# A change to a kernel

A Trainium2 kernel in raw Bass. Each change is traced through the code before it is run; then its result is given, and at the end why.

## The inputs

From the reference program:

~~~python
kernel_name = 'mk_adaln_d1_jaxref_r8_700f6c'
~~~

The reference program's inputs, by name, type and shape:

~~~text
L0_attn_hidden_states: float32 [4, 1024, 128]
L0_attn_Wqkv: float32 [384, 128]
L0_attn_bqkv: float32 [384]
L0_attn_Wd: float32 [128, 128]
L0_attn_bd: float32 [128]
L0_ffn_Wq: float32 [512, 128]
L0_ffn_keys: float32 [4, 128, 2, 64]
L0_ffn_down_embed: float32 [2048, 128]
L0_ffn_up_embed: float32 [2048, 128]
L0_ffn_Wg: float32 [512, 128]
L0_ffn_Wu: float32 [512, 128]
L0_ffn_Wd: float32 [128, 512]
L0_c: float32 [4, 128]
L0_wmod: float32 [128, 768]
~~~

## The kernel

This version passes the check below. Parts that the changes do not touch are left out, as marked.

~~~python
import concourse.bass as bass
from concourse import mybir
from contextlib import ExitStack
F32 = mybir.dt.float32
BF16 = mybir.dt.bfloat16
U32 = mybir.dt.uint32
ALU = mybir.AluOpType
ACT = mybir.ActivationFunctionType
AX = mybir.AxisListType
B, S, D = 4, 1024, 128
P = 128
NI = S // P
H, HD = 16, 8
G2 = H // 2
SCALE = HD ** -0.5
EPS = 1e-5
INTER, RH, NKEY, NEXP, TOPK = 512, 4, 128, 2048, 8
# ... lines 18 to 20 left out
KR = 48
NCH = NEXP // NKEY
PICKS = RH * TOPK
NT = PICKS
QT = 4
# ... lines 26 to 28 left out
C_ID, C_MASK, C_BONES = 0, P, 2 * P
C_COS = C_BONES + H
C_SIN = C_COS + S
C_DZ = C_SIN + S
C_IOTA = C_DZ + HD + 1
C_GRP = C_IOTA + NKEY
C_ALL = C_GRP + P // NT
def constants():
    import numpy as np
    c = np.zeros((P, C_ALL), np.float32)
    c[:, C_ID:C_ID + P] = np.eye(P)
    c[:, C_MASK:C_MASK + P] = np.triu(np.full((P, P), BIG), 1)
    row = np.arange(P)
    hh, d, g2 = row // 64, row // 8 % 8, row % 8
    c[row, C_BONES + 2 * g2 + hh] = 1.0
    t = np.arange(S, dtype=np.float32)
    cos, sin = np.cos(t), np.sin(t)
    c[:, C_COS:C_COS + S] = np.where(d[:, None] < 2, cos[None], 1.0)
    c[:, C_SIN:C_SIN + S] = np.where(d[:, None] == 0, -sin[None], np.where(d[:, None] == 1, sin[None], 0.0))
    c[:, C_DZ + HD] = 1.0
# ... lines 49 to 51 left out
def adaln_block(nc, x, wqkv, bqkv, wd, bd, wq, keys, down, up, wg, wu, wd2, cc, wmod, cst_in, out):
    ctx = ExitStack()
    with ctx:
        def sb(name, shape, dt=F32, at=ctx):
            return at.enter_context(nc.sbuf_tensor(name, shape, dt))
        def sem(name):
            return ctx.enter_context(nc.semaphore(name))
        def dram(name, shape, dt):
            return nc.dram_tensor(name, shape, dt, kind="Internal").ap()
        qs_d = dram("qs_d", [B, 2, KR, G2, S], BF16)
        ks_d = dram("ks_d", [B, 2, KR, G2, S], BF16)
        ed_d = dram("ed_d", [4, P, G2, 2, P], F32)
        dT_d = dram("dT_d", [P, NCH, D], F32)
        cst = sb("cst", [P, C_ALL])
        mod = sb("mod", [P, B, 6, D])
        wT = sb("wT", [P, 24, D])
# ... lines 68 to 82 stand in the diff
            "xa_ld", "xr_ld", "tab_ld",
            "ac_ready", "at_ps", "at_sb", "y_ps", "h2_ready", "var2", "sd2", "h2T_ps", "h2T_sb", "gu_ps", "sg", "act",
            "mlp_ps", "q_ps", "q_sb", "sim_ps", "sim_red", "sub_ready", "ex_ready",
            "hot_y", "r_ready", "w_ps", "g_ready", "su_ps", "su_sb", "acc_ps", "out_ready", "out_st",
            "dve", "passed_dve", "passed_pe", "passed_pool")
        s = {n: sem(n) for n in names}
        def link(eng, ins, own, count):
            count[0] += 1
            ins.then_inc(own, 1)
            eng.wait_ge(own, count[0])
        def run(parts):
            for _ in parts:
                pass
        def wait_alone(eng, what, value, passed):
            eng.wait_ge(s[what], value)
            eng.sem_inc(s[passed], 1)
        att = ExitStack()
        kall = sb("kall", [P, B, G2, S], BF16, at=att)
        ldg = sb("ldg", [P, B, NI, H], at=att)
        identb = sb("identb", [P, P], BF16, at=att)
        maskb = sb("maskb", [P, P], BF16, at=att)
        mx = sb("mx", [P, G2, P], BF16, at=att)
        qa = sb("qa", [P, 2, 2, G2, P], BF16, at=att)
        prep = ExitStack()
        xin = sb("xin", [P, B, NI, D], at=prep)
        stage = sb("stage", [P, 5, S], at=prep)
# ... lines 109 to 114 stand in the diff
        sc = sb("sc", [P, B], at=prep)
        scb = sb("scb", [P, B, P], at=prep)
        tmpm = sb("tmpm", [P, B, D], at=prep)
        st = sb("st", [P, NI, 6], at=prep)
        mv = sb("mv", [P, NI, 2], at=prep)
        sd = sb("sd", [P, NI], at=prep)
        rs = sb("rs", [P, NI], at=prep)
        hn = sb("hn", [P, NI, D], at=prep)
        wm = hn[:, 0:6, :].rearrange("p m d -> p (m d)")
        hT = sb("hT", [P, S], at=prep)
        t1, t2, qf, kf, prod = (stage[:, k, :] for k in range(5))
        over = ExitStack()
        dT = sb("dT", [P, NCH, D], at=over)
        over.close()
        qkp = sb("qkp", [P, 2, 3, S], BF16, at=prep)
        prep.close()
        qm = sb("qm", [P, 2, 2, G2, P], BF16, at=att)
        ed = sb("ed", [P, 4, G2, 2, P], at=att)
        et = sb("et", [P, 2, 8, P], at=att)
        mraw = sb("mraw", [P, 2, 2, G2, 2], at=att)
        mfin = sb("mfin", [P, G2, 2], at=att)
        esub = sb("esub", [P, 2, 2, H], at=att)
        es = sb("es", [P, 2, 2, H], at=att)
        rts = sb("rts", [P, 4, P], at=att)
        rsb = sb("rsb", [P, 2, 2, H, HD + 1], at=att)
        rdn = sb("rdn", [P, 2, 2 * H], at=att)
        rdb = sb("rdb", [P, NB], at=att)
        rn = sb("rn", [P, 2, 2, H, HD], at=att)
        rr = sb("rr", [P, 2, H, HD], at=att)
        xb = cst[:, C_COS:C_COS + 2 * NB * NB].rearrange("p (e j i) -> p e j i", e=2, j=NB)
        zb = sb("zb", [P, NB, NB], at=att)
        tb = sb("tb", [P, NB, NB], at=att)
        vt = sb("vt", [P, 2 * H, NB], at=att)
# ... lines 148 to 191 left out
        def block_of(s_):
            return s_ // 2
        def batch(s_, bb):
            return 2 * (s_ % 2) + bb
# ... lines 196 to 202 left out
        for s_ in range(STEPS):
# ... lines 204 to 238 left out
        for s_ in range(STEPS):
# ... lines 240 to 256 left out
        for s_ in range(STEPS):
# ... lines 258 to 292 left out
        at = 0
        for ss in range(STEPS - 1):
            at = max(at, next(g_ for g_ in range(LAST) if (ss, 1) in back_at[g_]) + 1)
            begin_at[at] = ss
            if block_of(ss + 1) <= 2:
                room = first[ss + 1] + len(chunks_of(ss + 1)) - at
                quota = -(-NOPS // room)
            else:
                quota = 3 if block_of(ss + 1) > 3 else 4
# ... lines 302 to 308 left out
            elif block_of(ss + 1) <= 2:
                latest = first[ss + 2] - 1
            else:
                latest = slot(ss + 2, 0, 2 * block_of(ss + 2))
            behind = 1 if block_of(ss + 1) > 2 else 0
            for k in range(7):
                groups_at[min(at + behind + k, latest)].append((ss, k))
        rT = pb[3][:, 0:512].rearrange("p (g n) -> p g n", g=4)
        solver = pb[3][:, 512:1024].rearrange("p (w b h d) -> p w b h d", w=2, b=2, h=H)
        px = solver[:, 0]
        pacc = solver[:, 1]
        def tile_of(c, e):
            at = c if e == 0 else (c + 2) % NC
            return slice(at * NB, (at + 1) * NB)
        def parity(view, e):
            return view.rearrange("p b (g e) d -> p b g e d", e=2)[:, :, :, e, :]
# ... lines 325 to 330 stand in the diff
        def spread_w(q):
            return pb[2][:, (q % 2) * 512:(q % 2) * 512 + 512].rearrange("p (j c g) -> p j c g", g=P // NT, c=NCH)
        def acc(i):
            return pb[3][:, (i % 2) * 512:(i % 2) * 512 + B * D].rearrange("p (b d) -> p b d", b=B)
# ... lines 335 to 350 stand in the diff
            ld(wnat[:, 16:20, :], wd2.rearrange("p (t d) -> p t d", d=P))
            kn = wnat[:, 20:24, :].rearrange("k (q m) (e n) -> k q m e n", q=2, e=2)
# ... lines 353 to 387 stand in the diff
            for s_ in range(STEPS):
                if s_ + 2 < STEPS:
                    sp.wait_ge(s["qm_ready"], 2 * s_ + 2)
                    load_qa(s_ + 2)
                for bb in range(2):
                    sp.wait_ge(s["ed_masked"], 2 * s_ + bb + 1)
                    sp.dma_start(ed_d[edn(s_, bb)], ed[:, edn(s_, bb), :, :, :]).then_inc(s[ed_st[bb]], 16)
                if s_ >= 2:
                    sp.wait_ge(s["z_ready"], s_ - 1)
                for bb in range(2):
                    sp.wait_ge(s[ed_st[bb]], 16 * (s_ + 1))
                    for c in range(NC):
                        sp.dma_start(xb[c * NB + bb * H:c * NB + (bb + 1) * H, s_ % 2, :, :],
                                     ed_d[edn(s_, bb), c * NB:(c + 1) * NB, :, :, c * NB:(c + 1) * NB].rearrange("j g e i -> (g e) j i")
                                     ).then_inc(s[x_ld[s_ % 2]], 16)
            sp.wait_ge(s["e_lg"], CHUNKS)
            for b in range(B):
                sp.dma_start(xs[:, b, 0:1, :], x[b, 0:P].rearrange("(i p) d -> p i d", p=P)).then_inc(s["xa_ld"], 16)
            sp.wait_ge(s["dT_st"], 16)
            sp.dma_start(down_s[:, :, :], dT_d).then_inc(s["tab_ld"], 16)
            sp.dma_start(up_s[:, :, :], up.rearrange("(c p) d -> p c d", p=P)).then_inc(s["tab_ld"], 16)
            for b in range(B):
                sp.dma_start(xs[:, b, 1:NI, :], x[b, P:S].rearrange("(i p) d -> p i d", p=P)).then_inc(s["xr_ld"], 16)
            for i in range(NI):
                sp.wait_ge(s["out_ready"], i + 1)
                sp.dma_start(out[:, i * P:(i + 1) * P, :].rearrange("b p d -> p b d"), xs[:, :, i, :]).then_inc(s["out_st"], 16)
            sp.wait_ge(s["out_st"], 16 * NI)
# ... lines 415 to 428 stand in the diff
                link(g, ins, s["pool_link"], n)
            def clear_inverse(ss):
                if ss:
                    g.wait_ge(s["z_ready"], ss)
                lk(nc.gpsimd.memset(zb[:, :, :], 0.0))
                nc.gpsimd.memset(zb[:, :, :].rearrange("p k i -> p (k i)")[:, 0:NB * NB:NB + 1], 1.0).then_inc(s["zb_ready"], 1)
            def mask(s_, bb):
                wait_alone(g, "exp_done", chunk(s_, bb, 1) + 1, "passed_pool")
                block_ed = ed[:, edn(s_, bb), :, :, :]
                nc.gpsimd.affine_select(out=block_ed, in_=block_ed, compare_op=ALU.is_ge, fill=zero, base=0,
                                        pattern=[[0, G2], [0, 2], [1, P]], channel_multiplier=-1).then_inc(s["ed_masked"], 1)
            def scaled(ss):
# ... lines 441 to 443 left out
                nc.gpsimd.tensor_tensor(xb[:, par, :, :], xb[:, par, :, :], rdb[:, :].unsqueeze(1).broadcast_to([P, NB, NB]), ALU.mult).then_inc(s["xb_ready"], 1)
            def right_side(ss):
                i, pr, par = block_of(ss), ss % 2, ss % 2
                to = rn[:, par, :, :, :]
                g.wait_ge(s["es_ready"], ss + 1)
                if ss >= 2:
                    g.wait_ge(s["px_done"], 4 * (ss - 1))
                lk(nc.gpsimd.tensor_tensor(to, a_all[:, 2 * pr:2 * pr + 2, i, :, 0:HD], es[:, par, :, :].unsqueeze(3).broadcast_to([P, 2, H, HD]), ALU.mult))
                g.wait_ge(s["r_evac"], 2 * ss + 2)
                lk(nc.gpsimd.tensor_tensor(to, to, rsb[:, par, :, :, 0:HD], ALU.add))
                g.wait_ge(s["rd_ready"], ss + 1)
                nc.gpsimd.tensor_tensor(to, to, rdn[:, par, :].rearrange("p (b h) -> p b h", b=2).unsqueeze(3).broadcast_to([P, 2, H, HD]), ALU.mult).then_inc(s["rn_ready"], 1)
            for s_ in range(STEPS):
                mask(s_, 0)
                mask(s_, 1)
                clear_inverse(s_)
                scaled(s_)
# ... lines 461 to 496 stand in the diff
                src = turn_bank("e", k)[:, :].rearrange("p (e k i) -> p e k i", e=2, k=4)
                if n < 2:
                    if n == 0 and s_ >= 2:
                        a.wait_ge(s["acc_done"], 3 * (s_ - 1))
                    dst = ed[:, edn(s_, bb), 4 * n:4 * n + 4, :, :].rearrange("p k e i -> p e k i")
                else:
                    m = off(s_, bb, n)
                    if m >= 2:
                        a.wait_ge(s[used_by[m - 2][0]], used_by[m - 2][1])
                    dst = et[:, m % 2, :, :].rearrange("p (e k) i -> p e k i", e=2)
                nc.scalar.activation(dst, src, ACT.Exp, scale=SCALE).then_inc(s["exp_done"], 1)
            def diagonal_weights(s_):
                a.wait_ge(s["mx_ready"], 2 * s_ + 2)
                if s_ >= 2:
                    a.wait_ge(s["rn_ready"], s_ - 1)
                nc.scalar.activation(es[:, s_ % 2, :, :], esub[:, s_ % 2, :, :], ACT.Exp, scale=SCALE).then_inc(s["es_ready"], 1)
            def sums_out(g_):
                for s_, bb in r_at[g_]:
# ... lines 515 to 517 left out
                    nc.scalar.activation(rts[:, :, :].rearrange("p g n -> p (g n)"), pb[3][:, 0:512], ACT.Copy).then_inc(s["rT_sb"], 1)
            def sums_back(g_):
                for s_, bb in back_at[g_]:
# ... lines 521 to 523 left out
                    nc.scalar.activation(rsb[:, s_ % 2, bb, :, :].rearrange("p h d -> p (h d)"), turn_bank("r", 2 * s_ + bb)[:, 0:H * (HD + 1)], ACT.Copy).then_inc(s["r_evac"], 1)
            def solved(ss, c):
                i, pr = block_of(ss), ss % 2
                rows = slice(c * NB, (c + 1) * NB)
                a.wait_ge(s["px_done"], 4 * ss + c + 1)
                for e in range(2):
                    done = nc.scalar.activation(parity(a_all[rows, 2 * pr:2 * pr + 2, i, :, 0:HD], e), parity(px[tile_of(c, e), :, :, :], e), ACT.Copy)
# ... lines 531 to 535 left out
            def turn_attention(i):
                nc.scalar.activation(ac.rearrange("p b (h d) -> p b h d", d=HD), a_all[:, :, i, :, 0:HD], ACT.Copy).then_inc(s["ac_ready"], 1)
                a.wait_ge(s["at_ps"], i + 1)
                nc.scalar.activation(aT.rearrange("p b n -> p (b n)"), pb[0][:, 0:512], ACT.Copy).then_inc(s["at_sb"], 1)
            def turn_normed(i):
# ... lines 541 to 543 left out
                nc.scalar.activation(h2T[:, :, :].rearrange("p b n -> p (b n)"), pb[0][:, 0:512], ACT.Copy).then_inc(s["h2T_sb"], 1)
# ... lines 545 to 550 left out
            def queries(i):
                for c in range(4):
                    a.wait_ge(s["q_ps"], 4 * i + c + 1)
                    nc.scalar.activation(qT[:, c, :, :].rearrange("p b n -> p (b n)"), pb[0][:, (c % 2) * 512:(c % 2) * 512 + 512], ACT.Copy).then_inc(s["q_sb"], 1)
# ... lines 555 to 557 left out
            def expert_gates(i):
                if i:
                    a.wait_ge(s["acc_ps"], i)
                for c in range(NCH):
                    a.wait_ge(s["su_ps"], NCH * i + c + 1)
# ... lines 563 to 586 left out
            for i in range(NI):
                if i + 1 < NI:
                    turn_normed(i + 1)
                    gates(i + 1)
                    queries(i + 1)
                    expert_gates(i + 1)
                    selection(i + 1)
                if i + 2 < NI:
                    turn_attention(i + 2)
# ... lines 596 to 649 stand in the diff
                if k:
                    if jobs[k - 1][0] == "unit":
                        pe.wait_ge(s["max_red"], units_of[k])
                    else:
                        pe.wait_ge(s["qm_ready"], turns_of[k])
                if kind == "turn":
                    pe.wait_ge(s["mx_ready"], turns_of[k] + 1)
                    for g2 in range(G2):
                        last = mm(pb[0][:, g2 * P:(g2 + 1) * P], mx[:, g2, :], identb[:, :], start=True, stop=True)
                    last.then_inc(s["mT_done"], 1)
                    return
# ... lines 661 to 667 stand in the diff
                last_block = c0 + w == (i + 1) * P
                for m in range(count):
                    for hh in range(2):
                        place = pb[0][:, hh * 512 + m * w:hh * 512 + (m + 1) * w]
                        last = mm(place, qa[64 * hh:64 * hh + KR, par, bb, g0 + m, :], kall[64 * hh:64 * hh + KR, batch(s_, bb), g0 + m, c0:c0 + w],
                                  start=True, stop=not last_block, skip_group_check=True)
                if last_block:
                    for m in range(count):
                        for hh in range(2):
                            last = mm(pb[0][:, hh * 512 + (m + 1) * w - P:hh * 512 + (m + 1) * w], identb[:, :], maskb[:, :], start=False, stop=True, skip_group_check=True)
                last.then_inc(s["max_lg"], 1)
            def scores(which):
                s_, bb, n = chunk_list[which]
                i, par = block_of(s_), s_ % 2
                if n == 0 or n == 2:
                    pe.wait_ge(s["qm_ready"], 2 * s_ + bb + 1)
                bank_free(pe, "e", which)
                to = turn_bank("e", which)
                for k, g2, hh, j in blocks(i, n):
                    last = mm(to[:, k * P:(k + 1) * P], kall[64 * hh:64 * hh + KR + 2, batch(s_, bb), g2, j * P:(j + 1) * P],
                              qm[64 * hh:64 * hh + KR + 2, par, bb, g2, :], start=True, stop=True)
                last.then_inc(s["e_lg"], 1)
            def sums_back(g_):
                for s_, bb in back_at[g_]:
                    pe.wait_ge(s["rT_sb"], 2 * s_ + bb + 1)
                    bank_free(pe, "r", 2 * s_ + bb)
                    to = turn_bank("r", 2 * s_ + bb)[:, 0:H * (HD + 1)].rearrange("p (g q d) -> p g q d", g=4, q=4)
                    for g4 in range(4):
                        last = mm(to[:, g4], rts[:, g4, :], pick, start=True, stop=True)
                    last.then_inc(s["rn_ps"], 1)
            started = set()
            def weighted_sums(g_):
                for s_, bb, n, ends in sums_at[g_]:
                    i = block_of(s_)
# ... lines 702 to 751 left out
            def attention_out(i):
                pe.wait_ge(s["ac_ready"], i + 1)
                if i:
                    pe.wait_ge(s["su_sb"], NCH * i)
# ... lines 756 to 770 left out
            def gates(i, cs=range(4)):
                pe.wait_ge(s["h2T_sb"], i + 1)
                for c in cs:
# ... lines 774 to 776 left out
                    mm(pair(c)[:, 512:1024], wT[:, 12 + c, :], hx, start=True, stop=True).then_inc(s["gu_ps"], 1)
            def queries(i):
                pe.wait_ge(s["act"], 4 * i + 4)
                for c in range(4):
                    if c >= 2:
                        pe.wait_ge(s["q_sb"], 4 * i + c - 1)
                    mm(pb[0][:, (c % 2) * 512:(c % 2) * 512 + 512], wT[:, 4 + c, :], hx, start=True, stop=True).then_inc(s["q_ps"], 1)
# ... lines 784 to 801 left out
            def expert_gates(i):
                pe.wait_ge(s["sim_red"], 4 * i + 4)
                for c in range(NCH):
                    if c >= 2:
                        pe.wait_ge(s["su_sb"], NCH * i + c - 1)
                    mm(pb[0][:, (c % 2) * 512:(c % 2) * 512 + 512], down_s[:, c, :], hx, start=True, stop=True).then_inc(s["su_ps"], 1)
# ... lines 808 to 875 left out
            for i in range(NI):
                more = i + 1 < NI
                run(spread(i, 0))
                if more:
                    turn_normed(i + 1)
                between(spread(i, 1), expert_sum(i, 0))
                if more:
                    gates(i + 1)
                between(spread(i, 2), expert_sum(i, 1))
                if more:
# ... lines 886 to 890 left out
                if more:
# ... lines 892 to 894 left out
                if more:
                    expert_gates(i + 1)
                if i + 2 < NI:
                    attention_out(i + 2)
        @block.vector
        def _(v):
            V = nc.vector
            n = [0]
            def lk(ins):
                link(v, ins, s["dve"], n)
# ... lines 905 to 914 stand in the diff
                bsrc = wrow[0:1, qk * D:(qk + 1) * D].rearrange("p (g e d) -> p e d g", g=G2, e=2)
                for w in range(2):
                    dst = wp[:, 2 * qk + w, :].rearrange("p (e d g) -> p e d g", e=2, g=G2)
                    bdst = brow[0:1, 2 * qk + w, :].rearrange("p (e d g) -> p e d g", e=2, g=G2)
# ... lines 919 to 940 stand in the diff
                lk(V.tensor_scalar(mod[:, :, m, :], mod[:, :, m, :], 0.0, 2.0, ALU.is_ge, ALU.mult))
                lk(V.tensor_scalar(mod[:, :, m, :], mod[:, :, m, :], -1.0, None, ALU.add))
# ... lines 943 to 999 stand in the diff
                if kind == "turn":
                    run(meanwhile)
                    v.wait_ge(s["mT_done"], turns_of[k] + 1)
                    V.tensor_tensor(qm[:, par, bb, :, :].rearrange("p g n -> p (g n)"), qa[:, par, bb, :, :].rearrange("p g n -> p (g n)"), pb[0][:, :],
                                    ALU.add).then_inc(s["qm_ready"], 1)
                    return
                g0, count, c0, w = max_units(s_)[u]
                for _ in range(3):
                    next(meanwhile, None)
                v.wait_ge(s["max_lg"], units_of[k] + 1)
                V.reduce_max(mraw[:, bb, :, g0:g0 + count, c0 // 512], pb[0][:, :].rearrange("p (e n) -> p e n", e=2)[:, :, 0:count * w].rearrange("p e (m n) -> p e m n", n=w),
                             AX.X).then_inc(s["max_red"], 1)
                if u < len(max_units(s_)) - 1:
                    return
                v.wait_ge(s["max_red"], units_of[k] + 1)
# ... lines 1015 to 1020 left out
                if 2 * s_ + bb:
                    v.wait_ge(s["mT_done"], 2 * s_ + bb)
                lk(V.tensor_scalar(mrow[:, :, :, KR], mf, -1.0, None, ALU.mult))
                lk(V.scalar_tensor_tensor(mrow[:, :, :, KR + 1], mf, -1.0, mrow[:, :, :, KR], ALU.mult, ALU.subtract))
                eb = esub[:, par, bb, :].rearrange("p (g e) -> p g e", e=2)
                lb = ldg[:, batch(s_, bb), i, :].rearrange("p (g e) -> p g e", e=2)
                if s_ >= 2:
                    v.wait_ge(s["es_ready"], s_ - 1)
                lk(V.tensor_tensor(eb, lb, mrow[:, :, :, KR], ALU.add))
                V.tensor_tensor(eb, eb, mrow[:, :, :, KR + 1], ALU.add).then_inc(s["mx_ready"], 1)
            def begin_inverse(ss):
# ... lines 1032 to 1038 left out
                v.sem_inc(s["rd_ready"], 1)
                lk(V.transpose(rdb[:, :], rdn[:, par, :]))
                v.wait_ge(s["dve"], n[0])
                v.sem_inc(s["rdb_ready"], 1)
            def inverse(ss):
# ... lines 1044 to 1046 left out
                for j in range(NB - 1):
                    w, u = NB - 1 - j, j + 1
                    v.wait_ge(s["dve"], n[0])
                    V.tensor_tensor(tb[:, 0:u, 0:w], xb[:, par, j:j + 1, u:].broadcast_to([P, u, w]),
                                    zb[:, 0:u, j:j + 1].broadcast_to([P, u, w]), ALU.mult).then_inc(s["dve"], 1)
# ... lines 1052 to 1054 left out
                    V.tensor_tensor(zb[:, 0:u, u:], zb[:, 0:u, u:], tb[:, 0:u, 0:w], ALU.add).then_inc(s["dve"], 1)
# ... lines 1056 to 1062 left out
            def next_rows(ss, c):
# ... lines 1064 to 1069 left out
                V.tensor_tensor(rr[rows, :, :, :], rr[rows, :, :, :], rn[rows, par, :, :, :], ALU.add).then_inc(s["rr_ready"], 1)
            def attention_out(i):
# ... lines 1072 to 1076 left out
                for t in range(B):
                    V.bn_stats(st2[:, t, :], xs[:, t, i, :]).then_inc(s["dve"], 1)
                n[0] += B
                v.wait_ge(s["dve"], n[0])
                for t in range(B):
                    V.bn_aggr(mv2[:, t, :], st2[:, t, :]).then_inc(s["dve"], 1)
                n[0] += B
                v.wait_ge(s["dve"], n[0])
                V.tensor_scalar(rs2[:, :], mv2[:, :, 1], EPS, None, ALU.add).then_inc(s["var2"], 1)
            def normed(i):
                v.wait_ge(s["sd2"], i + 1)
                lk(V.reciprocal(rs2[:, :], sd2[:, :]))
                for t in range(B):
                    V.tensor_scalar(h2[:, t, :], xs[:, t, i, :], mv2[:, t, 0:1], rs2[:, t:t + 1], ALU.subtract, ALU.mult).then_inc(s["dve"], 1)
# ... lines 1091 to 1093 left out
                V.tensor_tensor(h2[:, :, :], h2[:, :, :], mod[:, :, 3, :], ALU.add).then_inc(s["h2_ready"], 1)
            def gates(i):
                for c in range(4):
                    v.wait_ge(s["sg"], 4 * i + c + 1)
                    V.tensor_tensor(hid[:, c, :, :].rearrange("p b n -> p (b n)"), sg[:, c % 2, :], pair(c)[:, 512:1024], ALU.mult).then_inc(s["act"], 1)
# ... lines 1099 to 1115 left out
            def selection(i):
# ... lines 1117 to 1129 left out
                V.tensor_tensor(wsub[:, :, :], scs[:, :, :], scs[:, :, 0:1].broadcast_to([P, TH, TOPK]), ALU.subtract).then_inc(s["sub_ready"], 1)
# ... lines 1131 to 1163 left out
            def one_hots(i, t):
# ... lines 1165 to 1175 left out
                V.tensor_tensor(hoty[:, m % 2, :, :].rearrange("p j (k e) -> p j k e", e=4), iy4[:, mine, :].unsqueeze(2).broadcast_to(keys),
                                iotab[:, :].rearrange("p (k e) -> p k e", e=4).unsqueeze(1).broadcast_to(keys), ALU.is_equal).then_inc(s["hot_y"], 1)
                yield
                for part in range(3):
                    V.tensor_tensor(r4[:, part, m % 2, :, :, :], hotx[:, :, :, :], w4[:, part, mine, :].unsqueeze(2).broadcast_to(shape), ALU.mult).then_inc(s["r_ready"], 1)
                    yield
            def weigh(i, t):
                if t == 0:
                    v.wait_ge(s["su_sb"], NCH * (i + 1))
                for k in range(QT):
                    q = QT * (B * i + t) + k
                    part = su[:, :, t, :].rearrange("p c (g j) -> p c g j", j=NT)[:, :, :, k * (NT // QT):(k + 1) * (NT // QT)]
                    v.wait_ge(s["w_ps"], q + 1)
                    V.tensor_tensor(part, part, spread_w(q).rearrange("p j c g -> p c g j"), ALU.mult).then_inc(s["g_ready"], 1)
# ... lines 1190 to 1195 left out
            def finish(i):
                v.wait_ge(s["acc_ps"], i + 1)
                lk(V.tensor_tensor(tf, acc(i), mod[:, :, 5, :], ALU.mult))
                V.tensor_tensor(xs[:, :, i, :], xs[:, :, i, :], tf, ALU.add).then_inc(s["out_ready"], 1)
# ... lines 1200 to 1248 left out
            for i in range(NI):
                more = i + 1 < NI
# ... lines 1251 to 1282 left out
~~~

## The check

Each version is built for the chip and then run in the instruction-level simulator with its race detector on. The run must end, and the outputs must be finite and agree with the reference within bounds. A version can fail by a data race, a semaphore race, a deadlock, NaN or inf, wrong values, a read of memory that it has not written, or a refusal by the build. The simulator fills memory that was never written with NaN and refuses most reads of bytes that still belong to an earlier tile.

## Change 1, to the kernel above

~~~diff
--- before.py
+++ after.py
@@ -68,15 +68,16 @@
         bdrow = sb("bdrow", [1, 2, D])
         bdp = sb("bdp", [1, 3, D], BF16)
         onesb = sb("onesb", [1, P], BF16)
+        onesk = sb("onesk", [2, S], BF16)
         ones1 = sb("ones1", [1, P])
         a_all = sb("a_all", [P, B, NI, H, HD + 1])
         ident = cst[:, C_ID:C_ID + P]
         pb = [ctx.enter_context(nc.psum_tensor(f"pb{i}", [P, 1024], F32)) for i in range(4)]
         names = (
-            "w_in", "c_ready", "wt_ps", "wt_sb", "silu_c", "scb", "mod_ps", "mod_sb", "setup_dve", "pool_c", "bias_ps",
-            "h_ready", "hT_ps", "hT_sb", "var_ready", "sd_ready", "proj", "rope", "parts", "parts_st", "prod_ready",
+            "w_first", "w_in", "c_ready", "wt_ps", "wt_sb", "silu_c", "scb", "mod_ps", "mod_sb", "setup_dve", "bias_ps", "bcol_sb",
+            "h_ready", "hT_ps", "hT_sb", "var_ready", "sd_ready", "proj", "rope", "parts", "q_st0", "q_st1", "k_st0", "k_st1", "prod_ready",
             "ld_ps", "ld_sb", "v_ps", "v_sb", "dT_st",
-            "ka_ld", "kb_ld", "q_ld0", "q_ld1", "max_lg", "max_red", "mx_ready", "mT_done", "qm_ready", "es_ready",
+            "k1_ld", "ka_ld0", "ka_ld1", "kb_ld", "q_ld0", "q_ld1", "max_lg", "max_red", "mx_ready", "mT_done", "qm_ready", "es_ready",
             "e_lg", "exp_done", "av_done", "ed_masked", "ed_st0", "ed_st1", "x_ld0", "x_ld1",
             "r_done", "rT_sb", "rn_ps", "r_evac",
             "rd_ready", "rdb_ready", "xb_ready", "zb_ready", "pool_link", "rn_ready", "z_ready", "px_done", "acur", "acc_done", "rr_ready",
@@ -109,6 +110,7 @@
         wnat = stage[:, :, :].rearrange("p f (t d) -> p (f t) d", d=D)
         wrow = sb("wrow", [1, 3 * D], at=prep)
         brow = sb("brow", [1, 4, P], at=prep)
+        wvp = sb("wvp", [1, 3, 4, D], BF16, at=prep)
         wp = sb("wp", [P, 4, P], at=prep)
         bcol = sb("bcol", [P, 4], at=prep)
         cT = sb("cT", [P, B], at=prep)
@@ -325,6 +327,8 @@
         pick = ident.rearrange("p (q n) -> p q n", q=4)[:, :, 0:HD + 1]
         q_ld = ("q_ld0", "q_ld1")
         x_ld = ("x_ld0", "x_ld1")
+        parts_st = (("q_st0", "q_st1"), ("k_st0", "k_st1"))
+        ka_ld = ("ka_ld0", "ka_ld1")
         ed_st = ("ed_st0", "ed_st1")
         def edn(s_, bb):
             return 2 * (s_ % 2) + bb
@@ -335,16 +339,21 @@
         def pair(c):
             return pb[1 - c % 2]
         block = ctx.enter_context(nc.Block())
-        NSETUP_IN = [0]
+        setup_in = {"w_first": 0, "w_in": 0}
         @block.sync
         def _(sp):
-            w = s["w_in"]
-            def ld(dst, src):
-                sp.dma_start(dst, src).then_inc(w, 16)
-                NSETUP_IN[0] += 1
-            ld(cst[:, :], cst_in)
-            ld(wnat[:, 0:3, :], wqkv.rearrange("(t p) d -> p t d", p=P))
-            ld(wnat[:, 3, :], wd)
+            def ld(dst, src, group="w_in"):
+                sp.dma_start(dst, src).then_inc(s[group], 16)
+                setup_in[group] += 1
+            with nc.allow_non_contiguous_dma(reason="512 elements"):
+                ld(cT[:, :], cc.rearrange("b k -> k b"), "w_first")
+            ld(cst[:, 0:C_COS], cst_in[:, 0:C_COS], "w_first")
+            ld(wnat[:, 0:3, :], wqkv.rearrange("(t p) d -> p t d", p=P), "w_first")
+            ld(wnat[:, 3, :], wd, "w_first")
+            ld(wm, wmod, "w_first")
+            ld(wrow[:, :], bqkv.rearrange("(a n) -> a n", a=1), "w_first")
+            ld(bdrow[:, 0, :], bd.rearrange("(a n) -> a n", a=1), "w_first")
+            ld(xin[:, 0, :, :], x[0].rearrange("(i p) d -> p i d", p=P), "w_first")
             ld(wnat[:, 4:8, :], wq.rearrange("(t p) d -> p t d", p=P))
             ld(wnat[:, 8:12, :], wg.rearrange("(t p) d -> p t d", p=P))
             ld(wnat[:, 12:16, :], wu.rearrange("(t p) d -> p t d", p=P))
@@ -353,35 +362,39 @@
             for h in range(RH):
                 ld(kn[:, :, h // 2, h % 2, :], keys[h])
             ld(wnat[:, 24:24 + NCH, :], down.rearrange("(c p) d -> p c d", p=P))
-            ld(wrow[:, :], bqkv.rearrange("(a n) -> a n", a=1))
-            ld(bdrow[:, 0, :], bd.rearrange("(a n) -> a n", a=1))
-            with nc.allow_non_contiguous_dma(reason="512 elements"):
-                ld(cT[:, :], cc.rearrange("b k -> k b"))
-            ld(wm, wmod)
-            for b in range(B):
+            ld(cst[:, C_COS:C_ALL], cst_in[:, C_COS:C_ALL])
+            for b in range(1, B):
                 ld(xin[:, b, :, :], x[b].rearrange("(i p) d -> p i d", p=P))
+            sp.wait_ge(s["c_ready"], 2)
+            for hh in range(2):
+                sp.dma_start(kall[64 * hh + KR:64 * hh + KR + 2, :, :, :].rearrange("p b g n -> p (b g) n"),
+                             onesk[:, :].unsqueeze(1).broadcast_to([2, B * G2, S])).then_inc(s["k1_ld"], 16)
             sp.wait_ge(s["wt_sb"], (24 + NCH) // 4)
             sp.dma_start(dT_d, dT[:, :, :]).then_inc(s["dT_st"], 16)
-            sp.sem_inc(s["parts_st"], 16)
-            with sp.Fori(0, B) as b:
+            def load_qa(s_):
+                i = block_of(s_)
+                for bb in range(2):
+                    for hh in range(2):
+                        sp.dma_start(qa[64 * hh:64 * hh + KR, s_ % 2, bb, :, :], qs_d[batch(s_, bb), hh, :, :, i * P:(i + 1) * P]).then_inc(s[q_ld[s_ % 2]], 16)
+            def load_pair(pr):
+                sp.wait_ge(s[parts_st[0][pr]], 16 * 24)
+                load_qa(pr)
+                sp.wait_ge(s[parts_st[1][pr]], 16 * 24)
+                for bb in range(2):
+                    b = batch(pr, bb)
+                    for hh in range(2):
+                        sp.dma_start(kall[64 * hh:64 * hh + KR, b, :, 0:P], ks_d[b, hh, :, :, 0:P]).then_inc(s[ka_ld[pr]], 16)
+            for b in range(B):
                 for qk, dst, order in ((0, qs_d, (0, 0, 1, 1, 0, 2)), (1, ks_d, (0, 1, 0, 1, 2, 0))):
                     sp.wait_ge(s["parts"], 2 * b + qk + 1)
                     for hh in range(2):
                         for r, part in enumerate(order):
                             sp.dma_start(dst[b, hh, r * HD:(r + 1) * HD, :, :].rearrange("d g s -> (d g) s"),
-                                         qkp[64 * hh:64 * hh + 64, qk, part, :]).then_inc(s["parts_st"], 16)
-            sp.wait_ge(s["parts_st"], 16 * 24 * B + 16)
-            sp.wait_ge(s["pool_c"], 1)
-            def load_qa(s_):
-                i = block_of(s_)
-                for bb in range(2):
-                    for hh in range(2):
-                        sp.dma_start(qa[64 * hh:64 * hh + KR, s_ % 2, bb, :, :], qs_d[batch(s_, bb), hh, :, :, i * P:(i + 1) * P]).then_inc(s[q_ld[s_ % 2]], 16)
-            load_qa(0)
-            for b in range(B):
-                for hh in range(2):
-                    sp.dma_start(kall[64 * hh:64 * hh + KR, b, :, 0:P], ks_d[b, hh, :, :, 0:P]).then_inc(s["ka_ld"], 16)
-            load_qa(1)
+                                         qkp[64 * hh:64 * hh + 64, qk, part, :]).then_inc(s[parts_st[qk][b // 2]], 16)
+                    if (b, qk) == (2, 0):
+                        sp.wait_ge(s["c_ready"], 5)
+                        load_pair(0)
+            load_pair(1)
             for b in range(B):
                 for hh in range(2):
                     sp.dma_start(kall[64 * hh:64 * hh + KR, b, :, P:S], ks_d[b, hh, :, :, P:S]).then_inc(s["kb_ld"], 16)
@@ -415,14 +428,10 @@
         @block.gpsimd
         def _(g):
             nc.gpsimd.memset(ones1[:, :], 1.0).then_inc(s["c_ready"], 1)
+            nc.gpsimd.memset(onesk[:, :], 1.0).then_inc(s["c_ready"], 1)
             nc.gpsimd.memset(a_all[:, :, :, :, :], 1.0).then_inc(s["c_ready"], 1)
             nc.gpsimd.memset(mx[:, :, :], 0.0).then_inc(s["c_ready"], 1)
             nc.gpsimd.memset(qa[:, :, :, :, :], 0.0).then_inc(s["c_ready"], 1)
-            for hh in range(2):
-                g.wait_ge(s["c_ready"], 4 + hh)
-                nc.gpsimd.memset(kall[64 * hh + 32:64 * hh + 64, :, :, :], 1.0).then_inc(s["c_ready"], 1)
-            g.wait_ge(s["c_ready"], 6)
-            g.sem_inc(s["pool_c"], 1)
             zero = g.to_reg(0.0)
             n = [0]
             def lk(ins):
@@ -461,36 +470,41 @@
                 right_side(s_)
         @block.scalar
         def _(a):
-            a.wait_ge(s["w_in"], 16 * NSETUP_IN[0])
+            a.wait_ge(s["w_first"], 16 * setup_in["w_first"])
             nc.scalar.activation(sc[:, :], cT[:, :], ACT.Silu).then_inc(s["silu_c"], 1)
-            for n in range((24 + NCH) // 4):
+            def weights_turned(n):
                 a.wait_ge(s["wt_ps"], n + 1)
                 to = wT[:, 4 * n:4 * n + 4, :] if n < 6 else dT[:, 4 * n - 24:4 * n - 20, :]
                 nc.scalar.activation(to, pb[n % 4][:, 0:512].rearrange("p (t d) -> p t d", d=D), ACT.Copy).then_inc(s["wt_sb"], 1)
-            for b in range(B):
-                a.wait_ge(s["mod_ps"], b + 1)
-                nc.scalar.activation(mod[:, b, :, :].rearrange("p m d -> p (m d)"), pb[b][:, 0:768], ACT.Copy).then_inc(s["mod_sb"], 1)
             def deviations(b):
                 a.wait_ge(s["var_ready"], b + 1)
                 nc.scalar.activation(sd[:, :], rs[:, :], ACT.Sqrt).then_inc(s["sd_ready"], 1)
             def turned(b):
                 a.wait_ge(s["hT_ps"], b + 1)
                 nc.scalar.activation(hT[:, :], pb[0][:, :], ACT.Copy).then_inc(s["hT_sb"], 1)
-            def values(b, more):
-                if more:
+            def values(b):
+                a.wait_ge(s["v_ps"], b + 1)
+                nc.scalar.activation(a_all[:, b, :, :, 0:HD].rearrange("p i h d -> p (i h) d"), pb[3][:, :].rearrange("p (m d) -> p m d", d=HD), ACT.Copy).then_inc(s["v_sb"], 1)
+            def diagonal_logits(b):
+                a.wait_ge(s["ld_ps"], b + 1)
+                nc.scalar.activation(ldg[:, b, :, :].rearrange("p i h -> p (i h)"), pb[0][:, 0:NI * H], ACT.Copy).then_inc(s["ld_sb"], 1)
+            weights_turned(0)
+            for b in range(B):
+                a.wait_ge(s["mod_ps"], b + 1)
+                nc.scalar.activation(mod[:, b, :, :].rearrange("p m d -> p (m d)"), pb[b][:, 0:768], ACT.Copy).then_inc(s["mod_sb"], 1)
+            deviations(0)
+            a.wait_ge(s["w_in"], 16 * setup_in["w_in"])
+            for n in range(1, (24 + NCH) // 4):
+                weights_turned(n)
+            a.wait_ge(s["c_ready"], 5)
+            turned(0)
+            for b in range(B):
+                if b + 1 < B:
                     deviations(b + 1)
-                a.wait_ge(s["v_ps"], b + 1)
-                nc.scalar.activation(a_all[:, b, :, :, 0:HD].rearrange("p i h d -> p (i h) d"), pb[0][:, :].rearrange("p (m d) -> p m d", d=HD), ACT.Copy).then_inc(s["v_sb"], 1)
-                if more:
+                values(b)
+                if b + 1 < B:
                     turned(b + 1)
-                a.wait_ge(s["ld_ps"], b + 1)
-                nc.scalar.activation(ldg[:, b, :, :].rearrange("p i h -> p (i h)"), pb[3][:, 0:NI * H], ACT.Copy).then_inc(s["ld_sb"], 1)
-            a.wait_ge(s["c_ready"], 4)
-            deviations(0)
-            turned(0)
-            with a.Fori(0, B - 1) as b:
-                values(b, True)
-            values(B - 1, False)
+                diagonal_logits(b)
             def exponents(k):
                 s_, bb, n = chunk_list[k]
                 a.wait_ge(s["e_lg"], k + 1)
@@ -596,54 +610,75 @@
         @block.tensor
         def _(pe):
             mm = nc.tensor.matmul
-            pe.wait_ge(s["w_in"], 16 * NSETUP_IN[0])
-            for n in range((24 + NCH) // 4):
-                if n >= 4:
-                    pe.wait_ge(s["wt_sb"], n - 3)
+            pe.wait_ge(s["w_first"], 16 * setup_in["w_first"])
+            def turn_weights(n):
                 for t in range(4):
                     last = mm(pb[n % 4][:, t * P:(t + 1) * P], wnat[:, 4 * n + t, :], ident, start=True, stop=True)
                 last.then_inc(s["wt_ps"], 1)
+            turn_weights(0)
             pe.wait_ge(s["scb"], 1)
-            pe.wait_ge(s["wt_sb"], (24 + NCH) // 4)
+            pe.wait_ge(s["wt_sb"], 1)
             for b in range(B):
                 mm(pb[b][:, 0:512], scb[:, b, :], wm[:, 0:512], start=True, stop=True)
                 mm(pb[b][:, 512:768], scb[:, b, :], wm[:, 512:768], start=True, stop=True).then_inc(s["mod_ps"], 1)
-            pe.wait_ge(s["c_ready"], 4)
+            pe.wait_ge(s["w_in"], 16 * setup_in["w_in"])
+            for n in range(1, (24 + NCH) // 4):
+                if n < 4:
+                    pe.wait_ge(s["mod_sb"], n + 1)
+                else:
+                    pe.wait_ge(s["wt_sb"], n - 3)
+                turn_weights(n)
+            pe.wait_ge(s["c_ready"], 5)
             pe.wait_ge(s["setup_dve"], 1)
-            pe.wait_ge(s["mod_sb"], B)
+            pe.wait_ge(s["wt_sb"], (24 + NCH) // 4)
             for n in range(4):
                 last = mm(pb[3][:, n:n + 1], brow[0:1, n, :], ones1[0:1, 0:1], start=True, stop=True)
             last.then_inc(s["bias_ps"], 1)
             def turn(b):
                 pe.wait_ge(s["h_ready"], b + 1)
+                if b >= 2:
+                    pe.wait_ge(s["ld_sb"], b - 1)
                 for t in range(NI):
                     last = mm(pb[0][:, t * P:(t + 1) * P], hn[:, t, :], ident, start=True, stop=True)
                 last.then_inc(s["hT_ps"], 1)
-            def project(b, more):
-                pe.wait_ge(s["hT_sb"], b + 1)
+            def project(b, qk):
+                if qk == 0:
+                    pe.wait_ge(s["hT_sb"], b + 1)
+                if b or qk:
+                    pe.wait_ge(s["rope"], 2 * (2 * b + qk))
+                for w in range(2):
+                    for half in range(2):
+                        last = mm(pb[1 + w][:, half * 512:(half + 1) * 512], wp[:, 2 * qk + w, :], hT[:, half * 512:(half + 1) * 512], start=True, stop=True)
+                last.then_inc(s["proj"], 1)
+            def values(b):
+                if b:
+                    pe.wait_ge(s["v_sb"], b)
+                else:
+                    pe.wait_ge(s["bcol_sb"], 1)
+                for half in range(2):
+                    for part in range(3):
+                        mm(pb[3][:, half * 512:(half + 1) * 512], onesb[0:1, :], wvp[0:1, part, :, :].rearrange("a t d -> a (t d)"), start=part == 0, stop=False, skip_group_check=True)
                 for t in range(NI):
-                    mm(pb[0][:, t * P:(t + 1) * P], hT[:, t * P:(t + 1) * P], wT[:, 2, :], start=True, stop=False)
-                    last = mm(pb[0][:, t * P:(t + 1) * P], ones1[0:1, :], wrow[0:1, 2 * D:3 * D], start=False, stop=True)
+                    last = mm(pb[3][:, t * P:(t + 1) * P], hT[:, t * P:(t + 1) * P], wT[:, 2, :], start=False, stop=True, skip_group_check=True)
                 last.then_inc(s["v_ps"], 1)
-                for qk in range(2):
-                    if qk:
-                        pe.wait_ge(s["rope"], 2 * b + 1)
-                    for w in range(2):
-                        for half in range(2):
-                            last = mm(pb[1 + w][:, half * 512:(half + 1) * 512], wp[:, 2 * qk + w, :], hT[:, half * 512:(half + 1) * 512], start=True, stop=True)
-                    last.then_inc(s["proj"], 1)
-                pe.wait_ge(s["v_sb"], b + 1)
-                if more:
-                    turn(b + 1)
+            def diagonal_logits(b):
+                if b:
+                    pe.wait_ge(s["ld_sb"], b)
                 pe.wait_ge(s["prod_ready"], b + 1)
                 for t in range(NI):
-                    last = mm(pb[3][:, t * H:(t + 1) * H], prod[:, t * P:(t + 1) * P], cst[:, C_BONES:C_BONES + H], start=True, stop=True)
+                    last = mm(pb[0][:, t * H:(t + 1) * H], prod[:, t * P:(t + 1) * P], cst[:, C_BONES:C_BONES + H], start=True, stop=True)
                 last.then_inc(s["ld_ps"], 1)
-                pe.wait_ge(s["ld_sb"], b + 1)
             turn(0)
-            with pe.Fori(0, B - 1) as b:
-                project(b, True)
-            project(B - 1, False)
+            project(0, 0)
+            for b in range(B):
+                values(b)
+                project(b, 1)
+                if b + 1 < B:
+                    turn(b + 1)
+                    project(b + 1, 0)
+                diagonal_logits(b)
+            pe.wait_ge(s["ld_sb"], B)
+            pe.wait_ge(s["rope"], 4 * B)
             def max_job(k):
                 kind, s_, bb, u = jobs[k]
                 i, par = block_of(s_), s_ % 2
@@ -661,7 +696,9 @@
                 if u == 0 and bb == 0:
                     pe.wait_ge(s[q_ld[par]], 64 * (s_ // 2 + 1))
                     if s_ == 0:
-                        pe.wait_ge(s["ka_ld"], 16 * 2 * B)
+                        pe.wait_ge(s["k1_ld"], 32)
+                    if s_ < 2:
+                        pe.wait_ge(s[ka_ld[s_]], 16 * 4)
                     if s_ == 2:
                         pe.wait_ge(s["kb_ld"], 16 * 2 * B)
                 g0, count, c0, w = max_units(s_)[u]
@@ -905,10 +942,34 @@
             def restart():
                 v.sem_clear(s["dve"])
                 n[0] = 0
-            v.wait_ge(s["w_in"], 16 * NSETUP_IN[0])
-            v.wait_ge(s["c_ready"], 4)
-            V.tensor_copy(identb[:, :], ident)
-            lk(V.tensor_copy(maskb[:, :], cst[:, C_MASK:C_MASK + P]))
+            def after(ins):
+                ins.then_inc(s["dve"], 1)
+                n[0] += 1
+            def settled():
+                v.wait_ge(s["dve"], n[0])
+            def statistics(b):
+                for t in range(NI):
+                    after(V.bn_stats(st[:, t, :], xin[:, b, t, :]))
+                settled()
+                for t in range(NI):
+                    after(V.bn_aggr(mv[:, t, :], st[:, t, :]))
+                settled()
+                V.tensor_scalar(rs[:, :], mv[:, :, 1], EPS, None, ALU.add).then_inc(s["var_ready"], 1)
+            def normalise(b):
+                v.wait_ge(s["sd_ready"], b + 1)
+                lk(V.reciprocal(rs[:, :], sd[:, :]))
+                if b:
+                    v.wait_ge(s["hT_ps"], b)
+                for t in range(NI):
+                    after(V.tensor_scalar(hn[:, t, :], xin[:, b, t, :], mv[:, t, 0:1], rs[:, t:t + 1], ALU.subtract, ALU.mult))
+                settled()
+                lk(V.tensor_tensor(hn[:, :, :], hn[:, :, :], mod[:, b, 1:2, :].broadcast_to([P, NI, D]), ALU.mult))
+                V.tensor_tensor(hn[:, :, :], hn[:, :, :], mod[:, b, 0:1, :].broadcast_to([P, NI, D]), ALU.add).then_inc(s["h_ready"], 1)
+            v.wait_ge(s["w_first"], 16 * setup_in["w_first"])
+            after(V.memset(onesb[:, :], 1.0))
+            v.wait_ge(s["silu_c"], 1)
+            V.tensor_copy(scb[:, :, :], sc[:, :].unsqueeze(2).broadcast_to([P, B, P])).then_inc(s["scb"], 1)
+            statistics(0)
             v.wait_ge(s["wt_sb"], 1)
             for qk in range(2):
                 src = wT[:, qk, :].rearrange("p (g e d) -> p e d g", g=G2, e=2)
@@ -919,22 +980,27 @@
                     for dd, ss in ((dst, src), (bdst, bsrc)):
                         for e in range(2):
                             if w == 0:
-                                lk(V.tensor_copy(dd[:, e], ss[:, e]))
+                                after(V.tensor_copy(dd[:, e], ss[:, e]))
                             else:
-                                lk(V.tensor_copy(dd[:, e, 2:8], ss[:, e, 2:8]))
-                                lk(V.tensor_copy(dd[:, e, 0], ss[:, e, 1]))
-                                lk(V.tensor_copy(dd[:, e, 1], ss[:, e, 0]))
-            lk(V.memset(onesb[:, :], 1.0))
+                                after(V.tensor_copy(dd[:, e, 2:8], ss[:, e, 2:8]))
+                                after(V.tensor_copy(dd[:, e, 0], ss[:, e, 1]))
+                                after(V.tensor_copy(dd[:, e, 1], ss[:, e, 0]))
+            settled()
+            vrow = (wrow[0:1, 2 * D:3 * D], wrow[0:1, 0:D])
             for part in range(3):
+                after(V.tensor_copy(wvp[:, part, :, :], vrow[part % 2].unsqueeze(1).broadcast_to([1, 4, D])))
                 lk(V.tensor_copy(bdp[:, part, :], bdrow[:, part % 2, :]))
                 if part < 2:
+                    after(V.tensor_tensor(vrow[(part + 1) % 2], vrow[part % 2], wvp[:, part, 0, :], ALU.subtract))
                     lk(V.tensor_tensor(bdrow[:, (part + 1) % 2, :], bdrow[:, part % 2, :], bdp[:, part, :], ALU.subtract))
             v.sem_inc(s["setup_dve"], 1)
-            v.wait_ge(s["silu_c"], 1)
-            V.tensor_copy(scb[:, :, :], sc[:, :].unsqueeze(2).broadcast_to([P, B, P])).then_inc(s["scb"], 1)
             v.wait_ge(s["mod_sb"], B)
             for m in (1, 4):
-                lk(V.tensor_scalar(mod[:, :, m, :], mod[:, :, m, :], 1.0, None, ALU.add))
+                after(V.tensor_scalar(mod[:, :, m, :], mod[:, :, m, :], 1.0, None, ALU.add))
+            settled()
+            normalise(0)
+            after(V.tensor_copy(identb[:, :], ident))
+            after(V.tensor_copy(maskb[:, :], cst[:, C_MASK:C_MASK + P]))
             for m in (2, 5):
                 lk(V.tensor_scalar(tmpm[:, :, :], mod[:, :, m, :], -1.0, 0.25, ALU.mult, ALU.max))
                 lk(V.tensor_tensor(tmpm[:, :, :], tmpm[:, :, :], mod[:, :, m, :], ALU.max))
@@ -943,57 +1009,36 @@
                 lk(V.tensor_tensor(mod[:, :, m, :], mod[:, :, m, :], tmpm[:, :, :], ALU.mult))
             v.wait_ge(s["bias_ps"], 1)
             lk(V.tensor_copy(bcol[:, :], pb[3][:, 0:4]))
-            def normalise(b, later=True):
-                for t in range(NI):
-                    V.bn_stats(st[:, t, :], xin[:, b, t, :]).then_inc(s["dve"], 1)
-                n[0] += NI
-                v.wait_ge(s["dve"], n[0])
-                for t in range(NI):
-                    V.bn_aggr(mv[:, t, :], st[:, t, :]).then_inc(s["dve"], 1)
-                n[0] += NI
-                v.wait_ge(s["dve"], n[0])
-                V.tensor_scalar(rs[:, :], mv[:, :, 1], EPS, None, ALU.add).then_inc(s["var_ready"], 1)
-                v.wait_ge(s["sd_ready"], b + 1)
-                lk(V.reciprocal(rs[:, :], sd[:, :]))
-                if later:
-                    v.wait_ge(s["hT_ps"], b)
-                for t in range(NI):
-                    V.tensor_scalar(hn[:, t, :], xin[:, b, t, :], mv[:, t, 0:1], rs[:, t:t + 1], ALU.subtract, ALU.mult).then_inc(s["dve"], 1)
-                n[0] += NI
-                v.wait_ge(s["dve"], n[0])
-                lk(V.tensor_tensor(hn[:, :, :], hn[:, :, :], mod[:, b, 1:2, :].broadcast_to([P, NI, D]), ALU.mult))
-                V.tensor_tensor(hn[:, :, :], hn[:, :, :], mod[:, b, 0:1, :].broadcast_to([P, NI, D]), ALU.add).then_inc(s["h_ready"], 1)
-            def rotate_split(b, more):
-                restart()
-                if more:
+            v.sem_inc(s["bcol_sb"], 1)
+            v.wait_ge(s["w_in"], 16 * setup_in["w_in"])
+            v.wait_ge(s["c_ready"], 5)
+            v.wait_ge(s["dT_st"], 16)
+            for b in range(B):
+                if b + 1 < B:
+                    statistics(b + 1)
                     normalise(b + 1)
                 for qk, res in ((0, qf), (1, kf)):
                     v.wait_ge(s["proj"], 2 * b + qk + 1)
-                    V.scalar_tensor_tensor(t1[:, :], pb[1][:, :], bcol[:, 2 * qk:2 * qk + 1], cst[:, C_COS:C_COS + S], ALU.add, ALU.mult).then_inc(s["dve"], 1)
-                    V.scalar_tensor_tensor(t2[:, :], pb[2][:, :], bcol[:, 2 * qk + 1:2 * qk + 2], cst[:, C_SIN:C_SIN + S], ALU.add, ALU.mult).then_inc(s["dve"], 1)
-                    n[0] += 2
-                    v.wait_ge(s["dve"], n[0])
+                    V.scalar_tensor_tensor(t1[:, :], pb[1][:, :], bcol[:, 2 * qk:2 * qk + 1], cst[:, C_COS:C_COS + S], ALU.add, ALU.mult).then_inc(s["rope"], 1)
+                    V.scalar_tensor_tensor(t2[:, :], pb[2][:, :], bcol[:, 2 * qk + 1:2 * qk + 2], cst[:, C_SIN:C_SIN + S], ALU.add, ALU.mult).then_inc(s["rope"], 1)
+                    v.wait_ge(s["rope"], 2 * (2 * b + qk + 1))
                     lk(V.tensor_tensor(res[:, :], t1[:, :], t2[:, :], ALU.add))
-                    v.sem_inc(s["rope"], 1)
-                    if qk == 0:
-                        v.wait_ge(s["parts_st"], 16 * 24 * b + 16)
+                    if b:
+                        v.wait_ge(s[parts_st[qk][(b - 1) // 2]], 16 * 12 * (1 + (b - 1) % 2))
                     lk(V.tensor_copy(qkp[:, qk, 0, :], res[:, :]))
                     lk(V.tensor_tensor(t1[:, :], res[:, :], qkp[:, qk, 0, :], ALU.subtract))
                     lk(V.tensor_copy(qkp[:, qk, 1, :], t1[:, :]))
                     V.tensor_tensor(qkp[:, qk, 2, :], t1[:, :], qkp[:, qk, 1, :], ALU.subtract).then_inc(s["parts"], 1)
                     v.wait_ge(s["parts"], 2 * b + qk + 1)
+                if b:
+                    v.wait_ge(s["ld_ps"], b)
                 V.tensor_tensor(prod[:, :], qf[:, :], kf[:, :], ALU.mult).then_inc(s["prod_ready"], 1)
-                v.wait_ge(s["prod_ready"], b + 1)
+            v.wait_ge(s["prod_ready"], B)
             restart()
-            v.wait_ge(s["dT_st"], 16)
-            normalise(0, False)
-            with v.Fori(0, B - 1) as b:
-                rotate_split(b, True)
-            rotate_split(B - 1, False)
-            mrow = mx[:, :, :].rearrange("p g (e c) -> p g e c", e=2)
-            restart()
+            v.wait_ge(s["v_sb"], B)
             v.wait_ge(s["ld_sb"], B)
             lk(V.memset(pb[3][:, 0:512], 0.0))
+            mrow = mx[:, :, :].rearrange("p g (e c) -> p g e c", e=2)
             def max_job(k, meanwhile):
                 kind, s_, bb, u = jobs[k]
                 i, par = block_of(s_), s_ % 2
~~~

### Trace

1. Hunks in order.
   - Names: adds `onesk` [2,S] bf16. `w_in` splits into `w_first`/`w_in`, `parts_st` into four, `ka_ld` into two; `k1_ld` and `bcol_sb` are new; `pool_c` goes.
   - `wvp` [1,3,4,D] bf16 in `prep`; tuples `parts_st`, `ka_ld`.
   - SP: loads regrouped, `kall` rows 48-49 filled by DMA, `load_pair` placed inside the unrolled b loop.
   - Pool: the `kall` memsets and `pool_c` go.
   - ACT, PE, DVE: setup reordered and unrolled. `pb[3]` now takes values, `pb[0]` the diagonal logits, and `rope` counts two per projection.

2. Space. `onesk` is 2048 B, `wvp` 3072 B. The outer context: 9844+12288+12288+1024+768+256+2048+512+18432 = 57460. Early `att`: 65536+2048+256+256+2048+8192 = 78336. `prep`: 16384+20480+1536+2048+3072+2048+48+2048+2048+320+4096+4096+12288 = 70512. The peak is 206308 B against about 212992 usable (the Trainium skill's 224 − 16 KiB), so it fits with some padding. The later phase grows only by `onesk`; its total is partly in lines left out.

3. Load counts. `w_first` takes cT, cst, wnat 0:3, wnat 3, wm, wrow, bdrow, xin 0: 8 DMAs, 128. `w_in` takes 4+4+1+1+3 = 13, 208. Every wait is for the full count, so partial DMA completion cannot satisfy one. C_COS = 272 covers ident, mask and bones, needed early. Cos and sin come in `w_in`, which DVE awaits before the b loop.

4. Are `kall` rows 48-49 written before use? `sp.wait_ge(s["c_ready"], 2)` follows the memsets of `ones1` and `onesk`, the first two on Pool, whose queue is strict FIFO. Two DMAs copy [2,32,1024] onto partitions 48-49 and 112-113; DMA may start there. PE waits `k1_ld` 32 at the first max job. Scores read rows 0-49, max reads 0-47; rows 50-63 are unread. Closed.

5. PSUM during weight turning. n=0 uses `pb[0]`; `wt_sb` 1 precedes mod b=0 there. n=1,2,3 wait `mod_sb` 2,3,4. n=4 waits `wt_sb` 1, with `pb[0]`'s mod already evacuated by the earlier `mod_sb` 2. n=9 waits `wt_sb` 6. Bias goes into `pb[3]` after `wt_sb` 10, and values(0) waits `bcol_sb`, raised after DVE's linked copy. Closed.

6. Value bias. Part 0 puts bf16(v) in `wvp`, and `wrow[0:D]` gets the remainder; part 1 swaps back; part 2 takes the last remainder. The q bias formerly in `wrow[0:D]` was copied before `settled()`. Each `lk` waits for the preceding `after` too. PE waits `setup_dve`. Each `pb[3]` bank gets one `start` over all 512 columns, two bf16 additions, then four 128-column matmuls with `start=False`. The Trainium skill's PSUM page has these add where the bits are set, so the sum is right.

7. Setup cycle on DVE and ACT. DVE posts `var_ready` 1 before `wt_sb` 1. ACT does weights 0, mod 0-3, then `deviations(0)`; DVE normalises after `mod_sb` 4. `hn` aliases `wm`, and `mod_sb` 4 proves those matmuls ended. ACT then turns weights 1-9; SP stores dT; DVE waits `dT_st` before writing `qkp`, which reuses dT. No cycle.

8. PE loop, b=0: values(0); project(0,1) waits `rope` 2; turn(1) waits `h_ready` 2; project(1,0) waits `hT_sb` 2 and `rope` 4; diagonal(0) waits `prod_ready` 1 and writes `pb[0]`, whose hT was evacuated. b=1: turn(2) waits `ld_sb` 1. Last: diagonal(3) waits `ld_sb` 3, and `turned(3)` is already covered by `hT_sb` 4. ACT's order values(b), turned(b+1), diagonal(b) matches. DVE's prod write for b waits `ld_ps` b. Closed, with no deadlock.

9. The wait on `prod_ready` inside each trip is gone. Can qf be overwritten while prod(2) reads it? At b=3 DVE first runs two `rope` instructions and waits `rope` 14, then writes qf. Those run after prod(2) on DVE, whose queue is strict FIFO. Earlier trips also have `sd_ready`: `deviations(b+2)` follows `diagonal_logits(b)`, which needs prod(b). The final trip waits `prod_ready` 4 before `restart`, and all counted DVE increments are already met by links. Closed.

10. `qkp` reuse. b=1 waits pair 0 ≥ 192; b=2 waits 384; b=3 waits pair 1 ≥ 192. Each (b,qk) makes 12 DMAs, 192, and the next batch's increments need the next `parts`, so the counts are exact. `load_pair(0)`, after (2,0), waits 384 on q and k of b 0,1, all issued. `load_pair(1)` waits both of pair 1. `ka_ld` is 4 DMAs = 64; `q_ld` 64. `kb_ld` loads follow both pairs. `c_ready` 5 precedes the load into `qa`. Closed.

11. Formerly every `parts_st` was awaited before `load_qa(0)`. Now step 0 can start while b=3's `qkp` reads are in flight. Does anything of step 0 overwrite `qkp`? `qkp` lies at prep offset 58224-70512, before padding. The later `att` tiles share `prep`: qm to 8192, ed to 40960, et to 49152, the small ones to 49984, rts to rr up to 57792, zb 57792-61888, tb to 65984, vt to 70080. So zb, tb and vt overlap; qm, ed, et and mraw do not.

12. First write of zb: `clear_inverse(0)` on Pool, after `mask(0, 1)` has waited for exp of chunk (0,1,1). Block 0 has 16 blocks per batch, so that is about the fourth chunk. Ordering comes if a step 1 max job precedes that chunk's scores on PE: it waits `s[ka_ld[1]]` 64, and SP issues those only after `parts_st` of pair 1 reach 384, ending every `qkp` read. The lines that place jobs among chunks are left out. Step 1's jobs must finish before step 1's chunks, and its first job needs only to come before the last step 0 chunk. Printed lines neither show the opposite nor prove it. tb and vt come later, in the inverse, after zb.

13. Remaining tails. PE waits `ld_sb` 4 and `rope` 16 before reusing `pb[0]` to `pb[2]`; DVE waits `v_sb` and `ld_sb` before clearing `pb[3]`. `identb` and `maskb` are complete before `bcol_sb`, which PE awaited. Closed.

14. Weighing: no certain fault appears in the setup order, counts or operands. The riskiest new access is the zb memset against the last `qkp` DMA reads; the closing line would be `pe.wait_ge(s[ka_ld[s_]], 16 * 4)` for step 1, if placed early in the PE stream. A data race there is the main alternative. The forecast is a pass, with that reserve.

Verdict before the run: it passes the check (chance of passing: 66 in 100).

### Result

The version passed the check.

## Why change 1 passed

A near version failed with a data race:

~~~text
PsumBankConflict: PSUM bank conflict (core 0): PE WRITE(pb0) and the earlier Activation READ(pb0) both use PSUM bank 0, partitions 0-31, and nothing orders them: the earlier instruction is Activation instruction #29 and engine PE is only synchronized with Activation instructions through #28.
Prior Instruction I-965 : ACT Activation wait:S[ld_ps]>=3 out=[dt.float32@ldg_set+256:[[512, 128], [1, 128]]] in=[dt.float32@pb0_set:[[1024, 128], [1, 128]], 0, 1, 0] func=ActivationFunctionType.Copy  update:S[ld_sb]++1
[cut]
~~~

From that version to this one:

~~~diff
--- before.py
+++ after.py
@@ -663,4 +663,6 @@
                 last.then_inc(s["v_ps"], 1)
             def diagonal_logits(b):
+                if b:
+                    pe.wait_ge(s["ld_sb"], b)
                 pe.wait_ge(s["prod_ready"], b + 1)
                 for t in range(NI):
~~~

The tight place is `pb[0]`, which now takes both the turned `hn` and the diagonal logits. The rule comes from the message and the Trainium skill's PSUM page: two engines must not touch one bank in the same 32 partitions unless something orders them.

In the near version, `turn(2)` and `turn(3)` wait for `ld_sb` 1 and 2, which protects `diagonal_logits(1)` and `(2)`. The last trip has no `turn`. PE runs `values(3)`, `project(3, 1)`, then `diagonal_logits(3)`, whose `prod_ready` 4 proves only `ld_ps` 3, not that ACT has read the bank.

The message fits: the prior ACT read has `S[ld_ps]>=3` and output `ldg_set+256`, so it is b = 2. Counting ACT activations, `turned(3)` is #28 and `diagonal_logits(2)` is #29; PE's `hT_sb` 4 reaches only #28. The message names PE only as a writer of pb0; by this order it is `diagonal_logits(3)`.

The added `pe.wait_ge(s["ld_sb"], b)`, with b = 3, waits for #29. The kernel before the change kept these logits in `pb[3]` and ended each `project` with `pe.wait_ge(s["ld_sb"], b + 1)`.

On a chip. No chip run of this version is shown, and a pass in the simulator leaves that open.

The trace in hindsight. The forecast was right. The deciding step is 8, which states "diagonal(3) waits `ld_sb` 3"; it does not say that the last trip has no `turn` to carry an `ld_sb` wait, and step 14 ranks zb above it.

The space sums, 128 and 208 load counts, `rope` 14 and the 192/384 counts recount correctly.

Step 12 rests on the left-out placement of max jobs among chunks, and step 11's zb, tb and vt offsets use an NB whose definition is left out. The pass settles the zb and `qkp` doubt for the simulator only.

To carry over. When a PSUM bank gets a second use in an unrolled loop, check the last trip, where a conditional call that carried the wait on the other engine's read is skipped.
